# A change to a kernel

A Trainium2 kernel in raw Bass. Each change is traced through the code before it is run; then its result is given, and at the end why.

## The inputs

From the reference program:

~~~python
kernel_name = 'mk_gnn_preln_d1_gnn_r64_40eea1'
~~~

The reference program's inputs, by name, type and shape:

~~~text
x: float32 [100000, 128]
src: int32 [25000]
dst: int32 [25000]
edge_attr_64: float32 [25000, 64]
L0_gnn_msg_w1: float32 [192, 128]
L0_gnn_msg_b1: float32 [128]
L0_gnn_msg_w2: float32 [128, 128]
L0_gnn_msg_b2: float32 [128]
L0_gnn_upd_w1: float32 [256, 128]
L0_gnn_upd_b1: float32 [128]
L0_gnn_upd_w2: float32 [128, 128]
L0_gnn_upd_b2: float32 [128]
~~~

## The kernel

This version passes the check below. Parts that the changes do not touch are left out, as marked.

~~~python
import concourse.bass as bass
from concourse import mybir
from concourse.alu_op_type import AluOpType as ALU
from contextlib import ExitStack
def bass_preln_gnn(
    nc: bass.Bass,
    x: bass.AP,
    src: bass.AP,
    dst: bass.AP,
    edge_attr: bass.AP,
    msg_w1: bass.AP,
    msg_b1: bass.AP,
    msg_w2: bass.AP,
    msg_b2: bass.AP,
    upd_w1: bass.AP,
    upd_b1: bass.AP,
    upd_w2: bass.AP,
    upd_b2: bass.AP,
    out: bass.AP,
):
    f32 = mybir.dt.float32
    bf16 = mybir.dt.bfloat16
    i32 = mybir.dt.int32
    ACT = mybir.ActivationFunctionType
    AX = mybir.AxisListType
    NODES, D = x.shape
    EDGES, DE = edge_attr.shape
    EPS = 1e-5
    P = 128
    T = 16
    GN = P * T
    C = 4
    GE = P * C
    Q = T // 4
    G = -(-NODES // GN)
    LAST = G - 1
    R = 4
    QV = 2
    TV = 9
    assert 2 * DE == P and C == 4 and T == 16 and 8 < TV < 12
    assert G == -(-EDGES // GE) and LAST % R == 0
    NODE_LAST = NODES - GN
    EDGE_LAST = EDGES - GE
    CARRY_LAST = EDGE_LAST - 1 - (LAST - 1) * GE
    FAR = 1 << 20
    SQD = float(D) ** 0.5
    NT = T + 2 * C
    LN = 11
    NE = 6
    SB = 10
    SW = EDGES // SB
    FLAT = 4 * SW + (4 + SB) * GE + 2
    assert SW * SB == EDGES
    ctx = ExitStack()
    with ctx:
        def sb(name, shape, dt=f32):
            return ctx.enter_context(nc.sbuf_tensor(name, shape, dt))
        def ps(name):
            return ctx.enter_context(nc.psum_tensor(name, [P, 512], f32))
        def sem(name):
            return ctx.enter_context(nc.semaphore(name))
        mask_dram = nc.dram_tensor("mask_dram", [G, GE], bf16, kind="Internal").ap()
        src_sorted = nc.dram_tensor("src_sorted", [EDGES, 1], i32, kind="Internal").ap()
        dst_sorted = nc.dram_tensor("dst_sorted", [EDGES, 1], i32, kind="Internal").ap()
        erow_dram = nc.dram_tensor("erow_dram", [G * GE, D], f32, kind="Internal").ap()
        attr_sorted = nc.dram_tensor("attr_sorted", [EDGES, DE], f32, kind="Internal").ap()
# ... lines 67 to 71 left out
        c2_hi, c2_mid, c2_lo = (sb(n, [3, D], bf16) for n in ("c2_hi", "c2_mid", "c2_lo"))
        c2_rest, c2_rest2, c2_sum, c2_sum2 = (sb(n, [3, D]) for n in ("c2_rest", "c2_rest2", "c2_sum", "c2_sum2"))
        c2_parts = sb("c2_parts", [3, 4, D], bf16)
        ones3 = sb("ones3", [3, P], bf16)
        c2_rows = sb("c2_rows", [P, D])
        ident = sb("ident", [P, P])
        ones = sb("ones", [P, 1])
        pad = sb("pad", [1, 2])
        xin = [sb(f"xin{s}", [P, T, D]) for s in range(R)]
        y = [sb(f"y{s}", [P, T, D]) for s in range(2)]
        hT = [sb(f"hT{s}", [D, 512]) for s in range(2)]
        uT = [sb(f"uT{q}", [D, 4, P]) for q in range(Q)]
        xs = [sb(f"xs{s}", [P, C, D]) for s in range(2)]
        xd = [sb(f"xd{s}", [P, C, D]) for s in range(R)]
        ys = [sb(f"ys{s}", [P, C, D]) for s in range(2)]
        yd = [sb(f"yd{s}", [P, C, D]) for s in range(2)]
        ea = [sb(f"ea{s}", [P, C, DE]) for s in range(2)]
        mask = [sb(f"mask{s}", [P, GE], bf16) for s in range(2)]
        run = [sb(f"run{s}", [D, GE]) for s in range(2)]
        hsT, hdT, eaT = sb("hsT", [D, GE]), sb("hdT", [D, GE]), sb("eaT", [DE, GE])
        zT, mT, preT, ueT = sb("zT", [D, GE]), sb("mT", [D, GE]), sb("preT", [D, GE]), sb("ueT", [D, C, P])
# ... lines 93 to 100 left out
        DEXT = FLAT - GE - 2
# ... lines 102 to 107 left out
        far_flag = sb("far_flag", [G, 1])
        sf, df, wf = hsT[0:G, :], hdT[0:G, :], zT[0:G, :]
        same_next, bad = mT[0:G, :], preT[0:G, :]
        bad_sum = sb("bad_sum", [G, 2])
        mrow = sb("mrow", [G, GE], bf16)
        in_idx, out_idx = sb("in_idx", [P, G, 2, C], i32), sb("out_idx", [P, G, C], i32)
        g_idx = [sb(f"g_idx{s}", [P, 2, C], i32) for s in range(R)]
        o_idx = [sb(f"o_idx{s}", [P, C], i32) for s in range(R)]
        rank_col, src_col, dst_col = (o_idx[0][0:G, n:n + 1] for n in range(3))
        flags = sb("flags", [1, 2], i32)
        bT = [ps("bT0"), ps("bT1")]
        bP = [ps("bP0"), ps("bP1")]
        bO = [ps("bO0"), ps("bO1")]
        bM, bE = ps("bM"), ps("bE")
        s_x = [sem(f"s_x{s}") for s in range(R)]
        s_ea = [sem(f"s_ea{s}") for s in range(2)]
        s_src = [sem(f"s_src{s}") for s in range(2)]
        s_store = [sem(f"s_store{s}") for s in range(R)]
        s_erow = [sem(f"s_erow{s}") for s in range(R)]
        s_scat, s_back = sem("s_scat"), sem("s_back")
        s_w, s_dext, s_srow, s_mstore = sem("s_w"), sem("s_dext"), sem("s_srow"), sem("s_mstore")
        s_fill, s_ident, s_iota = sem("s_fill"), sem("s_ident"), sem("s_iota")
        s_idc, s_bad = sem("s_idc"), sem("s_bad")
        s_sorted_keys = sem("s_sorted_keys")
        s_flag_ps, s_flag = sem("s_flag_ps"), sem("s_flag")
        s_mrow, s_idf, s_idx_ps, s_idx = sem("s_mrow"), sem("s_idf"), sem("s_idx_ps"), sem("s_idx")
        s_w2t_ps, s_w2t, s_v_ps, s_v = sem("s_w2t_ps"), sem("s_w2t"), sem("s_v_ps"), sem("s_v")
        s_ln = sem("s_ln")
        s_root = sem("s_root")
        s_tiles_stats = sem("s_tiles_stats")
        s_y = sem("s_y")
        s_ye = sem("s_ye")
        s_y2, s_y3 = sem("s_y2"), sem("s_y3")
        s_rows = sem("s_rows")
        v_c2 = sem("v_c2")
        s_c2 = sem("s_c2")
        p_hT, p_ea, p_hs, p_hd = sem("p_hT"), sem("p_ea"), sem("p_hs"), sem("p_hd")
        p_pre, p_z, p_m, p_pree, p_out, p_oute = (sem(n) for n in ("p_pre", "p_z", "p_m", "p_pree", "p_out", "p_oute"))
        a_hT, a_ea, a_hs, a_hd, a_u, a_z, a_m, a_ue = (sem(n) for n in ("a_hT", "a_ea", "a_hs", "a_hd", "a_u", "a_z", "a_m", "a_ue"))
        v_run, v_pree, v_out, v_oute = sem("v_run"), sem("v_pree"), sem("v_out"), sem("v_oute")
        v_init = sem("v_init")
        r_blk, r_step, r_rank, r_row, r_scat, r_dma = (sem(n) for n in ("r_blk", "r_step", "r_rank", "r_row", "r_scat", "r_dma"))
        r_iota, r_col = sem("r_iota"), sem("r_col")
        s_gi, s_oi = sem("s_gi"), sem("s_oi")
        dst_blk = flat[0:G, 0:SW].bitcast(i32)
        pos_blk = flat[0:G, SW:2 * SW]
        cmp_a, cmp_b = flat[0:G, 2 * SW:3 * SW], flat[0:G, 3 * SW:4 * SW]
        base_f = 4 * SW
        own = flat[0:G, base_f:base_f + GE]
        own_b = flat[0:G, base_f + GE:base_f + 2 * GE]
# ... lines 158 to 160 left out
        def wait(eng, s, count):
            if not (isinstance(count, int) and count <= 0):
                eng.wait_ge(s, count)
        def filled(i, k, slots):
            return (R // slots) * i + k // slots + 1
        def node_rows(t, base):
            return t[bass.ds(base, GN), :].rearrange("(p t) d -> p t d", t=T)
        def attr_rows(t, base):
            return t[bass.ds(base, GE), :].rearrange("(p c) d -> p c d", c=C)
        def col(v):
            return v.rearrange("(n a) -> n a", a=1)
        W_LOADS = 11 * 16
        def plus_c2(eng, t):
            n = t.shape[1]
            return eng.tensor_tensor(out=t, in0=t, in1=c2_rows[:, :].rearrange("p (a d) -> p a d", a=1).to_broadcast([P, n, D]),
                                     op=ALU.add)
        block = ctx.enter_context(nc.Block())
        @block.sync
        def _(sp):
            def load_x(base, s):
                sp.dma_start(xin[s][:, :, :], node_rows(x, base)).then_inc(s_x[s], 16)
            def load_keys(d):
                mid = bass.AP(tensor=d.tensor, offset=d.offset + GE - 1, ap=[[GE, LAST - 1], [1, GE + 2]])
                sp.dma_start(dext[1:LAST, :], mid).then_inc(s_dext, 16)
                sp.dma_start(dext[0:1, 1:GE + 2], d[0:GE + 1].rearrange("(a n) -> a n", a=1)).then_inc(s_dext, 16)
                sp.dma_start(dext[LAST:G, 0:GE + 1], d[EDGE_LAST - 1:EDGES].rearrange("(a n) -> a n", a=1)).then_inc(s_dext, 16)
            def load_src(v):
                sp.dma_start(srow[0:LAST, :], v[0:LAST * GE].rearrange("(g n) -> g n", n=GE)).then_inc(s_srow, 16)
                sp.dma_start(srow[LAST:G, :], v[EDGE_LAST:EDGES].rearrange("(g n) -> g n", n=GE)).then_inc(s_srow, 16)
# ... lines 190 to 201 left out
                def attr_column(c):
                    rest = edge_attr[0:LAST * GE, :].rearrange("(g n) d -> g n d", n=GE)[:, c, :]
                    sp.dma_start(attr_row[0:LAST, :], rest).then_inc(r_row, 16)
                    sp.dma_start(attr_row[LAST:G, :], edge_attr[bass.ds(c + EDGE_LAST, 1), :]).then_inc(r_row, 16)
# ... lines 206 to 222 left out
            def load_edges(g, base, s):
                m = mask_dram[bass.ds(g, 1), :].rearrange("a n -> (a n)")
                sp.dma_start(mask[s][:, :], m.partition_broadcast(P)).then_inc(s_ea[s], 16)
                with sp.If(unsorted != 0):
                    sp.dma_start(ea[s][:, :, :], attr_rows(attr_sorted, base)).then_inc(s_ea[s], 16)
                with sp.If(unsorted == 0):
                    sp.dma_start(ea[s][:, :, :], attr_rows(edge_attr, base)).then_inc(s_ea[s], 16)
            load_edges(0, 0, 0)
            load_edges(1, GE, 1)
            def step(i, k):
                g = R * i + k
                static = isinstance(g, int)
                if not static or g + 3 <= LAST:
                    if not static or g > 0:
                        sp.wait_ge(s_store[(k - 1) % R], 16 * filled(i, k - 1, R))
                    load_x(NODE_LAST if static and g + 3 == LAST else (g + 3) * GN, (k + 3) % R)
                if not static or g + 2 <= LAST:
                    sp.wait_ge(p_ea, g + 1)
                    sp.wait_ge(v_run, g + 1)
                    load_edges(g + 2, EDGE_LAST if static and g + 2 == LAST else (g + 2) * GE, k % 2)
                sp.wait_ge(v_out, Q * (g + 1))
                sp.dma_start(node_rows(out, g * GN), xin[k % R][:, :, :]).then_inc(s_store[k % R], 16)
            def last_step():
                k = LAST % R
                last_before = (LAST - 1) % R
                sp.wait_ge(s_store[last_before], 16 * filled(0, LAST - 1, R))
                for q in range(Q):
                    sp.wait_ge(v_out, Q * LAST + q + 1)
                    sp.dma_start(node_rows(out, NODE_LAST)[:, 4 * q:4 * q + 4, :],
                                 xin[k][:, 4 * q:4 * q + 4, :]).then_inc(s_store[k], 16)
            for k in range(R):
                step(0, k)
            with sp.Fori(1, LAST // R - 1) as i:
                for k in range(R):
                    step(i, k)
            for k in range(R):
                step(LAST // R - 1, k)
            last_step()
            for k in range(R):
                sp.wait_ge(s_store[k], 16 * (LAST // R + Q * (k == 0)))
        @block.gpsimd
        def _(pool):
            def carry_wait(n=0):
                pool.tensor_tensor(out=pad[:, n:n + 1], in0=ident[0:1, 0:1], in1=ident[0:1, 0:1], op=ALU.add)
            pool.memset(dext[:, 0:1], -1).then_inc(s_fill, 1)
            pool.memset(dext[:, GE + 1:GE + 2], FAR).then_inc(s_fill, 1)
            pool.iota(gidx[:, :], pattern=[[0, 1]], base=0, channel_multiplier=1).then_inc(s_iota, 1)
            pool.memset(ident[:, :], 0.0).then_inc(s_ident, 1)
            pool.memset(ones[:, :], 1.0).then_inc(s_ident, 1)
            pool.wait_ge(s_ident, 2)
            pool.affine_select(out=ident[:, :], in_=ident[:, :], compare_op=ALU.not_equal, fill=1.0,
# ... lines 274 to 277 left out
            with pool.If(unsorted != 0):
                pool.iota(pos_blk, pattern=[[1, SW]], base=0, channel_multiplier=0,
                          allow_small_or_imprecise_dtypes=True).then_inc(r_iota, 1)
                pool.iota(own, pattern=[[1, GE]], base=0, channel_multiplier=0,
                          allow_small_or_imprecise_dtypes=True).then_inc(r_iota, 1)
                pool.wait_ge(r_rank, 1)
                pool.wait_ge(s_srow, 32)
                with pool.Fori(0, GE) as c:
                    pool.wait_ge(r_row, (c + 1) * 32)
                    pool.tensor_copy(rank_col, rank[:, bass.ds(c, 1)]).then_inc(r_col, 1)
                    pool.tensor_copy(src_col, srow[:, bass.ds(c, 1)]).then_inc(r_col, 1)
                    pool.tensor_copy(dst_col, dext[:, bass.ds(c + 1, 1)]).then_inc(r_col, 1)
                    pool.wait_ge(r_col, 3 * (c + 1))
                    carry_wait()
                    off = bass.IndirectOffsetOnAxis(rank_col, 0)
                    pool.indirect_dma_start(attr_sorted, off, attr_row, None).then_inc(r_scat, 16)
                    pool.indirect_dma_start(src_sorted, off, src_col, None).then_inc(r_scat, 16)
                    pool.indirect_dma_start(dst_sorted, off, dst_col, None).then_inc(r_scat, 16)
                    pool.wait_ge(r_scat, (c + 1) * 48)
                    carry_wait(1)
            def indices(g, r):
                pool.tensor_copy(g_idx[r][:, :, :], in_idx[:, bass.ds(g, 1), :, :].rearrange("p a n c -> p (a n) c")).then_inc(s_gi, 1)
            def gather(n, t, s, r):
                for c in range(C):
                    pool.indirect_dma_start(t[:, c, :], None, x,
                                            bass.IndirectOffsetOnAxis(g_idx[r][:, n, c:c + 1], 0)).then_inc(s_src[s], 16)
            def row_indices(g, s):
                pool.tensor_copy(o_idx[s][:, :], out_idx[:, g, :]).then_inc(s_oi, 1)
                pool.wait_ge(s_oi, g + 1)
                carry_wait()
            def scatter(s, done):
                for c in range(C):
                    pool.indirect_dma_start(out, bass.IndirectOffsetOnAxis(o_idx[s][:, c:c + 1], 0),
                                            xd[s][:, c, :], None,
                                            bounds_check=NODES - 1, oob_is_err=False).then_inc(done, 16)
            pool.wait_ge(s_idx, 2)
            indices(0, 0)
            indices(1, 1)
            pool.wait_ge(s_gi, 2)
            for k in range(2):
                gather(0, xs[k], k, k)
                gather(1, xd[k], k, k)
            pool.wait_ge(s_idx, 3)
            pool.wait_ge(s_w, W_LOADS)
            pool.wait_ge(s_flag, 2)
            late = pool.value_load(flags[0:1, 1:2])
            def step(i, k):
                g = R * i + k
                static = isinstance(g, int)
                if not static or g + 2 <= LAST:
                    indices(g + 2, (k + 2) % R)
                    pool.wait_ge(s_ye, 2 * g + 1)
                    pool.wait_ge(s_gi, g + 3)
                    carry_wait()
                    gather(0, xs[k % 2], k % 2, (k + 2) % R)
                    if not static or g >= 2:
                        pool.wait_ge(s_erow[(k - 2) % R], C * 16 * filled(i, k - 2, R))
                pool.wait_ge(s_ye, 2 * (g + 1))
                plus_c2(pool, xd[k % R][:, :, :]).then_inc(s_rows, 1)
                if not static or g + 2 <= LAST:
                    gather(1, xd[(k + 2) % R], k % 2, (k + 2) % R)
                if not static or g > 0:
                    p = (k - 1) % R
                    pool.wait_ge(v_oute, g)
                    pool.wait_ge(s_store[p], 16 * filled(i, k - 1, R))
                    row_indices(g - 1, p)
                    with pool.If(late == 0):
                        scatter(p, s_erow[p])
                    with pool.If(late != 0):
                        for c in range(C):
                            pool.dma_start(erow_dram[bass.ds((g - 1) * GE + c * P, P), :],
                                           xd[p][:, c, :]).then_inc(s_erow[p], 16)
            for k in range(R):
                step(0, k)
            with pool.Fori(1, LAST // R - 1) as i:
                for k in range(R):
                    step(i, k)
            for k in range(R):
                step(LAST // R - 1, k)
            step(LAST // R, 0)
            pool.wait_ge(v_oute, G)
            row_indices(LAST, 0)
            pool.wait_ge(s_store[0], 16 * (LAST // R + Q))
            for k in range(R):
                pool.wait_ge(s_erow[k], C * 16 * (LAST // R))
            scatter(0, s_scat)
            pool.wait_ge(s_scat, 16 * C)
            with pool.If(late != 0):
                with pool.Fori(0, LAST) as g:
                    pool.tensor_copy(o_idx[0][:, :], out_idx[:, g, :]).then_inc(s_oi, 1)
                    for c in range(C):
                        pool.dma_start(xd[0][:, c, :], erow_dram[bass.ds(g * GE + c * P, P), :]).then_inc(s_back, 16)
                    pool.wait_ge(s_back, 16 * C * (g + 1))
                    pool.wait_ge(s_oi, G + g + 1)
                    carry_wait()
                    scatter(0, s_scat)
                    pool.wait_ge(s_scat, 16 * C * (g + 2))
                    carry_wait(1)
        @block.scalar
        def _(act):
            def relu_scaled(o, i):
                return nc.scalar.activation(o, i, ACT.Relu, scale=SQD)
            def norm_tiles(s, r, js):
                for j in js:
                    last = nc.scalar.activation(y[s][:, j, :], xin[r][:, j, :], ACT.Identity,
                                                scale=rstd[s][:, j:j + 1], bias=shift[s][:, j:j + 1])
                    if j == 3 * T // 4 - 1:
                        last.then_inc(s_y2, 1)
                    if j == T - 1:
                        last.then_inc(s_y3, 1)
            def norm_edges(s, r, js):
                for j in js:
                    t, tile, k = (xs[s], ys, j) if j < C else (xd[r], yd, j - C)
                    last = nc.scalar.activation(tile[s][:, k, :], t[:, k, :], ACT.Identity,
                                                scale=rstd[s][:, T + j:T + j + 1], bias=shift[s][:, T + j:T + j + 1])
                    if k == C - 1:
                        last.then_inc(s_ye, 1)
            act.wait_ge(s_dext, 48)
            for t, v in ((W2, msg_w2), (U1b, upd_w1[D:2 * D, :]), (b2, col(msg_b2)), (b1, col(msg_b1)), (c1, col(upd_b1)),
                         (W1a, msg_w1[0:D, :]), (W1b, msg_w1[D:D + DE, :]), (U1a, upd_w1[0:D, :]), (U2, upd_w2),
                         (c2, upd_b2.partition_broadcast(3)), (c2_rows, upd_b2.partition_broadcast(P))):
                act.dma_start(t[:, :], v).then_inc(s_w, 16)
            def root(chain, j=slice(0, NT)):
                act.wait_ge(s_ln, LN * chain + 6)
                nc.scalar.activation(st_root[:, j], st_v[:, j], ACT.Sqrt).then_inc(s_root, 1)
# ... lines 403 to 405 left out
            act.wait_ge(s_v_ps, 1)
            nc.scalar.activation(V[:, :], bE[:, 0:D], ACT.Copy).then_inc(s_v, 1)
            nc.scalar.activation(vb[:, :], bE[:, D:D + 1], ACT.Copy).then_inc(s_v, 1)
            act.wait_ge(s_v, 2)
            act.wait_ge(s_w, W_LOADS)
            act.wait_ge(p_hT, 1)
            relu_scaled(hT[0][:, :], bT[0][:, :]).then_inc(a_hT, 1)
# ... lines 413 to 417 left out
            def evac_u(g, k):
                act.wait_ge(p_pre, Q * g + k + 1)
                nc.scalar.activation(uT[k][:, :, :].rearrange("d c p -> d (c p)"), bP[0][:, :], ACT.Relu,
                                     bias=c1[:, 0:1]).then_inc(a_u, 1)
# ... lines 422 to 474 left out
        @block.vector
        def _(dve):
            nc.vector.memset(run[1][:, :], 0.0).then_inc(v_init, 1)
            nc.vector.memset(ones3[:, :], 1.0).then_inc(v_init, 1)
            def stats(r, js):
                for j in js:
                    t, k = (xin[r], j) if j < T else (xs[r % 2], j - T) if j < T + C else (xd[r], j - T - C)
                    last = nc.vector.bn_stats(st[:, j, :], t[:, k, :])
                return last
            dve.wait_ge(s_dext, 48)
            dve.wait_ge(s_fill, 2)
            nc.vector.tensor_tensor(out=bad[:, :], in0=d_cur, in1=d_next, op=ALU.is_gt).then_inc(s_idc, 1)
            dve.wait_ge(s_idc, 1)
            nc.vector.reduce_sum(bad_sum[:, 0:1], bad[:, :], axis=AX.X).then_inc(s_bad, 1)
            dve.wait_ge(s_flag_ps, 1)
            nc.vector.tensor_copy(flags[0:1, 0:1], bE[0:1, 0:1]).then_inc(s_flag, 1)
            dve.wait_ge(s_flag, 1)
            unsorted = dve.value_load(flags[0:1, 0:1])
            with dve.If(unsorted != 0):
                dve.wait_ge(r_iota, 2)
                dve.wait_ge(s_iota, 1)
                nc.vector.tensor_copy(df[:, :], d_cur).then_inc(r_dma, 1)
                nc.vector.tensor_scalar(bound[:, :], gidx[:, :], float(GE), float(EDGE_LAST), ALU.mult, ALU.min).then_inc(r_dma, 1)
                dve.wait_ge(r_dma, 2)
                nc.vector.tensor_scalar(own, own, bound[:, 0:1], None, ALU.add).then_inc(r_dma, 1)
                dve.wait_ge(r_dma, 3)
                for b in range(SB):
# ... lines 502 to 504 left out
                    def count_column(c):
                        n = c * 4 + b * 4 * GE
                        wait(dve, r_step, n)
                        nc.vector.tensor_scalar(cmp_a, dst_blk, df[:, bass.ds(c, 1)], 32768.0, ALU.subtract, ALU.mult).then_inc(r_step, 1)
                        dve.wait_ge(r_step, n + 1)
                        nc.vector.scalar_tensor_tensor(out=cmp_b, in0=cmp_a, scalar=own_b[:, bass.ds(c, 1)], in1=pos_blk,
                                                       op0=ALU.subtract, op1=ALU.add).then_inc(r_step, 1)
                        dve.wait_ge(r_step, n + 2)
                        nc.vector.tensor_scalar(cmp_a, cmp_b, 0.0, None, ALU.is_lt).then_inc(r_step, 1)
                        dve.wait_ge(r_step, n + 3)
                        nc.vector.reduce_sum(part[:, b, bass.ds(c, 1)], cmp_a, axis=AX.X).then_inc(r_step, 1)
# ... lines 516 to 524 left out
            V_ = nc.vector
# ... lines 526 to 529 left out
            def index_table(n, t, bank):
                dve.wait_ge(s_idx_ps, n + 1)
                V_.tensor_copy(t.rearrange("p g c -> p c g"),
                               bank[:, 0:C * G].rearrange("p (c g) -> p c g", c=C)).then_inc(s_idx, 1)
            index_table(0, in_idx[:, :, 0, :], bT[0])
            index_table(1, in_idx[:, :, 1, :], bT[1])
            V_.tensor_scalar(bound[:, :], gidx[:, :], float(GN), float(GN), ALU.mult, ALU.add).then_inc(s_idc, 1)
            V_.tensor_scalar(lastg[:, :], gidx[:, :], float(LAST), float(FAR), ALU.is_equal, ALU.mult).then_inc(s_idc, 1)
            dve.wait_ge(s_idc, 4)
            V_.tensor_scalar(bound[:, :], bound[:, :], float(NODE_LAST), lastg[:, 0:1], ALU.min, ALU.add).then_inc(s_idc, 1)
            dve.wait_ge(s_idf, 2)
            V_.scalar_tensor_tensor(out=wf[:, :], in0=same_next[:, :], scalar=float(FAR), in1=df[:, :],
                                    op0=ALU.mult, op1=ALU.add).then_inc(s_idf, 1)
            dve.wait_ge(s_idc, 5)
            V_.tensor_scalar(bad[:, :], df[:, :], bound[:, 0:1], None, ALU.is_ge).then_inc(s_idc, 1)
            dve.wait_ge(s_idc, 6)
            V_.reduce_sum(bad_sum[:, 1:2], bad[:, :], axis=AX.X).then_inc(s_bad, 1)
            index_table(2, out_idx[:, :, :], bP[0])
            dve.wait_ge(s_flag_ps, 2)
            V_.tensor_copy(flags[0:1, 1:2], bO[1][0:1, 0:1]).then_inc(s_flag, 1)
            def ln_variance(chain, s, j=slice(0, NT)):
                n = LN * chain
                dve.wait_ge(s_tiles_stats, 1 if j.stop == T else 2 * chain)
                V_.tensor_tensor(out=st_dif[:, j], in0=st[:, j, 1], in1=st[:, j, 4], op=ALU.subtract).then_inc(s_ln, 1)
                V_.scalar_tensor_tensor(out=st_q[:, j], in0=st[:, j, 2], scalar=float(D) * EPS, in1=st[:, j, 5],
                                        op0=ALU.add, op1=ALU.add).then_inc(s_ln, 1)
                V_.tensor_tensor(out=st_sum[:, j], in0=st[:, j, 1], in1=st[:, j, 4], op=ALU.add).then_inc(s_ln, 1)
                dve.wait_ge(s_ln, n + 1)
                V_.tensor_tensor(out=st_dd[:, j], in0=st_dif[:, j], in1=st_dif[:, j], op=ALU.mult).then_inc(s_ln, 1)
                dve.wait_ge(s_ln, n + 3)
                V_.tensor_scalar(mean[s][:, j], st_sum[:, j], 0.5, None, ALU.mult).then_inc(s_ln, 1)
                dve.wait_ge(s_ln, n + 4)
                V_.scalar_tensor_tensor(out=st_v[:, j], in0=st_dd[:, j], scalar=float(D) / 4, in1=st_q[:, j],
                                        op0=ALU.mult, op1=ALU.add).then_inc(s_ln, 1)
            def ln_inverse(chain, j=slice(0, NT)):
                dve.wait_ge(s_root, chain + 1)
                V_.reciprocal(st_r[:, j], st_root[:, j]).then_inc(s_ln, 1)
            def ln_newton1(chain, j=slice(0, NT)):
                dve.wait_ge(s_ln, LN * chain + 7)
                V_.scalar_tensor_tensor(out=st_dd[:, j], in0=st_r[:, j], scalar=-0.5, in1=st_r[:, j],
                                        op0=ALU.mult, op1=ALU.mult).then_inc(s_ln, 1)
            def ln_newton2(chain, j=slice(0, NT)):
                dve.wait_ge(s_ln, LN * chain + 8)
                V_.tensor_tensor(out=st_q[:, j], in0=st_dd[:, j], in1=st_v[:, j], op=ALU.mult).then_inc(s_ln, 1)
            def ln_rstd(chain, s, j=slice(0, NT)):
                dve.wait_ge(s_ln, LN * chain + 9)
                V_.scalar_tensor_tensor(out=rstd[s][:, j], in0=st_q[:, j], scalar=1.5, in1=st_r[:, j],
                                        op0=ALU.add, op1=ALU.mult).then_inc(s_ln, 1)
            def ln_shift(chain, s, j=slice(0, NT)):
                dve.wait_ge(s_ln, LN * chain + 10)
                V_.scalar_tensor_tensor(out=shift[s][:, j], in0=mean[s][:, j], scalar=-1.0, in1=rstd[s][:, j],
                                        op0=ALU.mult, op1=ALU.mult).then_inc(s_ln, 1)
            def with_c2(g, r):
                dve.wait_ge(s_y, (Q - 1) * g + QV)
                dve.wait_ge(s_w, W_LOADS)
                plus_c2(nc.vector, xin[r][:, 0:4 * QV, :]).then_inc(v_c2, 1)
            def norm_tile(s, r, k):
                return V_.tensor_scalar(y[s][:, k, :], xin[r][:, k, :], mean[s][:, k:k + 1], rstd[s][:, k:k + 1],
                                        ALU.subtract, ALU.mult)
            def norm(g, r, q, start=None):
                s = r % 2
                start = 4 * q if start is None else start
                for k in range(start, min(4 * q + 4, TV)):
                    last = norm_tile(s, r, k)
                last.then_inc(s_y, 1)
# ... lines 595 to 637 left out
            def add_out(g, r, q):
                dve.wait_ge(p_out, Q * g + q + 1)
                if q == 0:
                    dve.wait_ge(v_c2, g + 1)
                if q >= 2:
                    dve.wait_ge((s_y2, s_y3)[q - 2], g + 1)
                o = xin[r][:, 4 * q:4 * q + 4, :].rearrange("p t d -> p (t d)")
                V_.tensor_tensor(out=o, in0=bO[q % 2][:, :], in1=o, op=ALU.add).then_inc(v_out, 1)
            def group(i, k):
                g, s = R * i + k, k % 2
                more = not isinstance(g, int) or g < LAST
                if more:
                    nxt = (k + 1) % R
                    dve.wait_ge(s_x[nxt], 16 * filled(i, k + 1, R))
                    dve.wait_ge(s_ln, LN * (g + 2))
                    stats(nxt, range(T)).then_inc(s_tiles_stats, 1)
                    dve.wait_ge(s_src[1 - s], 2 * C * 16 * filled(i, k + 1, 2))
                    stats(nxt, range(T, NT)).then_inc(s_tiles_stats, 1)
                    wait(dve, s_ye, 2 * g)
                    wait(dve, s_y, (Q - 1) * g)
                    wait(dve, s_y3, g)
                add_out(g, k % R, 0)
                if more:
                    ln_variance(g + 2, 1 - s)
                dve.wait_ge(a_m, g + 1)
                wait(dve, v_run, g)
                dve.wait_ge(s_ea[s], 32 * filled(i, k, 2))
                last_col = CARRY_LAST if isinstance(g, int) and g == LAST else GE - 1
                V_.tensor_tensor_scan(run[s][:, :], mask[s][:, :], mT[:, :], run[1 - s][:, last_col:last_col + 1],
                                      ALU.mult, ALU.add).then_inc(v_run, 1)
                if more:
                    ln_inverse(g + 2)
# ... lines 670 to 688 left out
                    norm(g + 1, (k + 1) % R, 2)
                    with_c2(g + 1, (k + 1) % R)
                add_out(g, k % R, 2)
                if not more:
                    add_out(g, k % R, 3)
                dve.wait_ge(p_oute, g + 1)
                dve.wait_ge(s_rows, g + 1)
                o = xd[k % R][:, :, :]
                V_.tensor_tensor(out=o, in0=bE[:, :].rearrange("p (c d) -> p c d", c=C), in1=o, op=ALU.add).then_inc(v_oute, 1)
                if more:
                    add_out(g, k % R, 3)
            dve.wait_ge(v_init, 1)
            for k in range(R):
# ... lines 702 to 707 left out
        def _(pe):
            mm = nc.tensor.matmul
            pe.wait_ge(s_ident, 3)
            pe.wait_ge(s_bad, 1)
            mm(bE[0:1, 0:1], bad_sum[:, 0:1], ones[0:G, 0:1], start=True, stop=True).then_inc(s_flag_ps, 1)
            for n, (t, bank) in enumerate(((sf, bT[0]), (df, bT[1]), (wf, bP[0]))):
                pe.wait_ge(s_idf, n + 1)
                for c in range(C):
                    last = nc.tensor.transpose(bank[:, c * G:(c + 1) * G],
                                               t[:, :].rearrange("g (p c) -> g c p", c=C)[:, c, :], ident[0:G, 0:G])
                last.then_inc(s_idx_ps, 1)
            pe.wait_ge(s_bad, 2)
            mm(bO[1][0:1, 0:1], bad_sum[:, 1:2], ones[0:G, 0:1], start=True, stop=True).then_inc(s_flag_ps, 1)
            pe.wait_ge(s_w, W_LOADS)
            nc.tensor.transpose(bM[:, 0:D], W2[:, :], ident[:, :]).then_inc(s_w2t_ps, 1)
            pe.wait_ge(s_w2t, 1)
            pe.wait_ge(s_flag, 1)
            mm(bE[:, 0:D], W2T[:, :], U1b[:, :], start=True, stop=True)
            mm(bE[:, D:D + 1], U1b[:, :], b2[:, 0:1], start=True, stop=True).then_inc(s_v_ps, 1)
            def transposed(bank, tiles):
                for k, t in enumerate(tiles):
                    last = nc.tensor.transpose(bank[:, k * P:(k + 1) * P], t, ident[:, :])
                return last
            def quarter(s, q):
                return [y[s][:, k, :] for k in range(4 * q, 4 * q + 4)]
            def update(g, k, h):
                pe.wait_ge(a_hT, Q * g + k + 1)
                mm(bP[0][:, :], U1a[:, :], h[:, :], start=True, stop=True).then_inc(p_pre, 1)
            def bias(bank, g):
                if isinstance(g, int) and g == 0:
                    pe.wait_ge(s_c2, 8)
                    pe.wait_ge(v_init, 2)
                mm(bank[:, :], ones3[:, :], c2_parts[:, :, :].rearrange("n a d -> n (a d)"), start=True, stop=False)
            def output(bank, u, biased):
                for c in range(4):
                    last = mm(bank[:, c * D:(c + 1) * D], u[:, c, :], U2[:, :], start=not biased, stop=not biased or c == 3)
                return last
            pe.wait_ge(s_idx, 3)
            pe.wait_ge(s_y, 1)
            transposed(bT[0], quarter(0, 0)).then_inc(p_hT, 1)
            pe.wait_ge(s_v, 2)
            pe.wait_ge(s_flag, 2)
            def group(i, k):
                g, s = R * i + k, k % 2
                more = not isinstance(g, int) or g < LAST
                pe.wait_ge(s_y, (Q - 1) * g + 2)
                wait(pe, a_hT, Q * g)
                pe.wait_ge(s_ea[s], 32 * filled(i, k, 2))
                wait(pe, a_m, g)
                transposed(bT[1], quarter(s, 1)).then_inc(p_hT, 1)
                transposed(bM, [ea[s][:, c:c + 2, :].rearrange("p c d -> p (c d)") for c in range(0, C, 2)]).then_inc(p_ea, 1)
                wait(pe, a_u, Q * g)
                update(g, 0, hT[0])
                pe.wait_ge(s_ye, 2 * g + 1)
                pe.wait_ge(a_hT, Q * g + 1)
                transposed(bT[0], [ys[s][:, c, :] for c in range(C)]).then_inc(p_hs, 1)
                pe.wait_ge(s_y, (Q - 1) * g + 3)
                pe.wait_ge(s_y2, g + 1)
# ... lines 766 to 778 left out
                pe.wait_ge(a_z, g + 1)
                mm(bM[:, :], V[:, :], zT[:, :], start=True, stop=True).then_inc(p_m, 1)
                pe.wait_ge(a_hd, g + 1)
                mm(bP[1][:, :], U1a[:, :], hdT[:, :], start=True, stop=True).then_inc(p_pree, 1)
                pe.wait_ge(a_u, Q * g + 2)
                update(g, 2, hT[0])
                pe.wait_ge(s_y3, g + 1)
                transposed(bT[1], quarter(s, 3)).then_inc(p_hT, 1)
                output(bO[1], uT[1], False).then_inc(p_out, 1)
                pe.wait_ge(v_out, Q * g + 1)
                bias(bO[0], g)
                pe.wait_ge(a_u, Q * g + 3)
                update(g, 3, hT[1])
                output(bO[0], uT[2], True).then_inc(p_out, 1)
                if more:
                    pe.wait_ge(s_y, (Q - 1) * g + 4)
                    transposed(bT[0], quarter(1 - s, 0)).then_inc(p_hT, 1)
                def update_edges():
                    wait(pe, v_oute, g)
                    pe.wait_ge(a_ue, g + 1)
                    output(bE, ueT, False).then_inc(p_oute, 1)
                if more:
                    update_edges()
                pe.wait_ge(v_out, Q * g + 2)
                bias(bO[1], g)
                pe.wait_ge(a_u, Q * g + 4)
                output(bO[1], uT[3], True).then_inc(p_out, 1)
                if not more:
                    update_edges()
# ... lines 808 to 813 left out
_INS = ['x', 'src', 'dst', 'edge_attr_64', 'L0_gnn_msg_w1', 'L0_gnn_msg_b1', 'L0_gnn_msg_w2', 'L0_gnn_msg_b2',
        'L0_gnn_upd_w1', 'L0_gnn_upd_b1', 'L0_gnn_upd_w2', 'L0_gnn_upd_b2']
def kernel(**inputs):
# ... lines 817 to 822 left out
    for name in _INS:
        a = _np.ascontiguousarray(inputs[name])
        arrays[f"in_{name}_dram"] = a
        args.append(nc.dram_tensor(f"in_{name}_dram", a.shape, _mybir.dt.from_np(a.dtype), kind="ExternalInput").ap())
    x = arrays["in_x_dram"]
    args.append(nc.dram_tensor("out_dram", x.shape, _mybir.dt.from_np(x.dtype), kind="ExternalOutput").ap())
# ... lines 829 to 832 left out
~~~

## The check

Each version is built for the chip and then run in the instruction-level simulator with its race detector on. The run must end, and the outputs must be finite and agree with the reference within bounds. A version can fail by a data race, a semaphore race, a deadlock, NaN or inf, wrong values, a read of memory that it has not written, or a refusal by the build. The simulator fills memory that was never written with NaN and refuses most reads of bytes that still belong to an earlier tile.

## Change 1, to the kernel above

~~~diff
--- before.py
+++ after.py
@@ -37,6 +37,7 @@
     R = 4
     QV = 2
     TV = 9
+    AHEAD = 2
     assert 2 * DE == P and C == 4 and T == 16 and 8 < TV < 12
     assert G == -(-EDGES // GE) and LAST % R == 0
     NODE_LAST = NODES - GN
@@ -75,13 +76,13 @@
         ones3 = sb("ones3", [3, P], bf16)
         c2_rows = sb("c2_rows", [P, D])
         ident = sb("ident", [P, P])
-        ones = sb("ones", [P, 1])
+        ones = sb("ones", [P, P])
         pad = sb("pad", [1, 2])
         xin = [sb(f"xin{s}", [P, T, D]) for s in range(R)]
         y = [sb(f"y{s}", [P, T, D]) for s in range(2)]
         hT = [sb(f"hT{s}", [D, 512]) for s in range(2)]
         uT = [sb(f"uT{q}", [D, 4, P]) for q in range(Q)]
-        xs = [sb(f"xs{s}", [P, C, D]) for s in range(2)]
+        xs = [sb(f"xs{s}", [P, C, D]) for s in range(R)]
         xd = [sb(f"xd{s}", [P, C, D]) for s in range(R)]
         ys = [sb(f"ys{s}", [P, C, D]) for s in range(2)]
         yd = [sb(f"yd{s}", [P, C, D]) for s in range(2)]
@@ -111,9 +112,10 @@
         bad_sum = sb("bad_sum", [G, 2])
         mrow = sb("mrow", [G, GE], bf16)
         in_idx, out_idx = sb("in_idx", [P, G, 2, C], i32), sb("out_idx", [P, G, C], i32)
-        g_idx = [sb(f"g_idx{s}", [P, 2, C], i32) for s in range(R)]
-        o_idx = [sb(f"o_idx{s}", [P, C], i32) for s in range(R)]
-        rank_col, src_col, dst_col = (o_idx[0][0:G, n:n + 1] for n in range(3))
+        row_idx = sb("row_idx", [P, G, C], i32)
+        o_idx = sb("o_idx", [P, C], i32)
+        rank_col, src_col, dst_col = (o_idx[0:G, n:n + 1] for n in range(3))
+        skip = sb("skip", [P, 1])
         flags = sb("flags", [1, 2], i32)
         bT = [ps("bT0"), ps("bT1")]
         bP = [ps("bP0"), ps("bP1")]
@@ -121,10 +123,11 @@
         bM, bE = ps("bM"), ps("bE")
         s_x = [sem(f"s_x{s}") for s in range(R)]
         s_ea = [sem(f"s_ea{s}") for s in range(2)]
-        s_src = [sem(f"s_src{s}") for s in range(2)]
+        s_src = [sem(f"s_src{s}") for s in range(R)]
         s_store = [sem(f"s_store{s}") for s in range(R)]
-        s_erow = [sem(f"s_erow{s}") for s in range(R)]
-        s_scat, s_back = sem("s_scat"), sem("s_back")
+        s_keep = [sem(f"s_keep{s}") for s in range(R)]
+        s_scat = [sem(f"s_scat{s}") for s in range(R)]
+        s_late, s_back = sem("s_late"), sem("s_back")
         s_w, s_dext, s_srow, s_mstore = sem("s_w"), sem("s_dext"), sem("s_srow"), sem("s_mstore")
         s_fill, s_ident, s_iota = sem("s_fill"), sem("s_ident"), sem("s_iota")
         s_idc, s_bad = sem("s_idc"), sem("s_bad")
@@ -138,7 +141,6 @@
         s_y = sem("s_y")
         s_ye = sem("s_ye")
         s_y2, s_y3 = sem("s_y2"), sem("s_y3")
-        s_rows = sem("s_rows")
         v_c2 = sem("v_c2")
         s_c2 = sem("s_c2")
         p_hT, p_ea, p_hs, p_hd = sem("p_hT"), sem("p_ea"), sem("p_hs"), sem("p_hd")
@@ -148,7 +150,7 @@
         v_init = sem("v_init")
         r_blk, r_step, r_rank, r_row, r_scat, r_dma = (sem(n) for n in ("r_blk", "r_step", "r_rank", "r_row", "r_scat", "r_dma"))
         r_iota, r_col = sem("r_iota"), sem("r_col")
-        s_gi, s_oi = sem("s_gi"), sem("s_oi")
+        s_skip, s_oi = sem("s_skip"), sem("s_oi")
         dst_blk = flat[0:G, 0:SW].bitcast(i32)
         pos_blk = flat[0:G, SW:2 * SW]
         cmp_a, cmp_b = flat[0:G, 2 * SW:3 * SW], flat[0:G, 3 * SW:4 * SW]
@@ -229,9 +231,15 @@
                     sp.dma_start(ea[s][:, :, :], attr_rows(edge_attr, base)).then_inc(s_ea[s], 16)
             load_edges(0, 0, 0)
             load_edges(1, GE, 1)
+            def keep_rows(g, s):
+                sp.wait_ge(v_oute, g + 1)
+                sp.dma_start(erow_dram[bass.ds(g * GE, GE), :].rearrange("(p c) d -> p c d", c=C),
+                             xd[s][:, :, :]).then_inc(s_keep[s], 16)
             def step(i, k):
                 g = R * i + k
                 static = isinstance(g, int)
+                if not static or g > 0:
+                    keep_rows(g - 1, (k - 1) % R)
                 if not static or g + 3 <= LAST:
                     if not static or g > 0:
                         sp.wait_ge(s_store[(k - 1) % R], 16 * filled(i, k - 1, R))
@@ -245,6 +253,7 @@
             def last_step():
                 k = LAST % R
                 last_before = (LAST - 1) % R
+                keep_rows(LAST - 1, last_before)
                 sp.wait_ge(s_store[last_before], 16 * filled(0, LAST - 1, R))
                 for q in range(Q):
                     sp.wait_ge(v_out, Q * LAST + q + 1)
@@ -258,6 +267,7 @@
             for k in range(R):
                 step(LAST // R - 1, k)
             last_step()
+            keep_rows(LAST, LAST % R)
             for k in range(R):
                 sp.wait_ge(s_store[k], 16 * (LAST // R + Q * (k == 0)))
         @block.gpsimd
@@ -295,83 +305,53 @@
                     pool.indirect_dma_start(dst_sorted, off, dst_col, None).then_inc(r_scat, 16)
                     pool.wait_ge(r_scat, (c + 1) * 48)
                     carry_wait(1)
-            def indices(g, r):
-                pool.tensor_copy(g_idx[r][:, :, :], in_idx[:, bass.ds(g, 1), :, :].rearrange("p a n c -> p (a n) c")).then_inc(s_gi, 1)
-            def gather(n, t, s, r):
+            def gather(n, t, g):
                 for c in range(C):
                     pool.indirect_dma_start(t[:, c, :], None, x,
-                                            bass.IndirectOffsetOnAxis(g_idx[r][:, n, c:c + 1], 0)).then_inc(s_src[s], 16)
-            def row_indices(g, s):
-                pool.tensor_copy(o_idx[s][:, :], out_idx[:, g, :]).then_inc(s_oi, 1)
-                pool.wait_ge(s_oi, g + 1)
-                carry_wait()
-            def scatter(s, done):
+                                            bass.IndirectOffsetOnAxis(in_idx[:, g, n, c:c + 1], 0)).then_inc(s_src[g % R], 16)
+            def scatter(g):
                 for c in range(C):
-                    pool.indirect_dma_start(out, bass.IndirectOffsetOnAxis(o_idx[s][:, c:c + 1], 0),
-                                            xd[s][:, c, :], None,
-                                            bounds_check=NODES - 1, oob_is_err=False).then_inc(done, 16)
+                    pool.indirect_dma_start(out, bass.IndirectOffsetOnAxis(row_idx[:, g, c:c + 1], 0), xd[g % R][:, c, :], None,
+                                            bounds_check=NODES - 1, oob_is_err=False).then_inc(s_scat[g % R], 16)
             pool.wait_ge(s_idx, 2)
-            indices(0, 0)
-            indices(1, 1)
-            pool.wait_ge(s_gi, 2)
-            for k in range(2):
-                gather(0, xs[k], k, k)
-                gather(1, xd[k], k, k)
-            pool.wait_ge(s_idx, 3)
-            pool.wait_ge(s_w, W_LOADS)
+            for g in range(AHEAD):
+                gather(0, xs[g % R], g)
+                gather(1, xd[g % R], g)
+            pool.wait_ge(s_idx, 4)
+            for g in range(G):
+                n, old = g + AHEAD, g + AHEAD - R
+                if n < G:
+                    if old >= 0:
+                        pool.wait_ge(s_ye, 2 * old + 1)
+                    gather(0, xs[n % R], n)
+                    if old >= 0:
+                        pool.wait_ge(s_scat[n % R], 16 * C * (old // R + 1))
+                        pool.wait_ge(s_keep[n % R], 16 * (old // R + 1))
+                    gather(1, xd[n % R], n)
+                if g > 0:
+                    pool.wait_ge(v_oute, g)
+                    pool.wait_ge(s_store[(g - 1) % R], 16 * ((g - 1) // R + 1))
+                    scatter(g - 1)
+            pool.wait_ge(v_oute, G)
+            pool.wait_ge(s_store[LAST % R], 16 * (LAST // R + Q))
+            scatter(LAST)
+            for k in range(R):
+                pool.wait_ge(s_scat[k], 16 * C * (LAST // R + (k == 0)))
             pool.wait_ge(s_flag, 2)
             late = pool.value_load(flags[0:1, 1:2])
-            def step(i, k):
-                g = R * i + k
-                static = isinstance(g, int)
-                if not static or g + 2 <= LAST:
-                    indices(g + 2, (k + 2) % R)
-                    pool.wait_ge(s_ye, 2 * g + 1)
-                    pool.wait_ge(s_gi, g + 3)
+            with pool.If(late != 0):
+                for k in range(R):
+                    pool.wait_ge(s_keep[k], 16 * (LAST // R + (k == 0)))
+                with pool.Fori(0, G) as g:
+                    pool.tensor_copy(o_idx[:, :], out_idx[:, g, :]).then_inc(s_oi, 1)
+                    pool.dma_start(xd[0][:, :, :], erow_dram[bass.ds(g * GE, GE), :].rearrange("(p c) d -> p c d", c=C)).then_inc(s_back, 16)
+                    pool.wait_ge(s_back, 16 * (g + 1))
+                    pool.wait_ge(s_oi, g + 1)
                     carry_wait()
-                    gather(0, xs[k % 2], k % 2, (k + 2) % R)
-                    if not static or g >= 2:
-                        pool.wait_ge(s_erow[(k - 2) % R], C * 16 * filled(i, k - 2, R))
-                pool.wait_ge(s_ye, 2 * (g + 1))
-                plus_c2(pool, xd[k % R][:, :, :]).then_inc(s_rows, 1)
-                if not static or g + 2 <= LAST:
-                    gather(1, xd[(k + 2) % R], k % 2, (k + 2) % R)
-                if not static or g > 0:
-                    p = (k - 1) % R
-                    pool.wait_ge(v_oute, g)
-                    pool.wait_ge(s_store[p], 16 * filled(i, k - 1, R))
-                    row_indices(g - 1, p)
-                    with pool.If(late == 0):
-                        scatter(p, s_erow[p])
-                    with pool.If(late != 0):
-                        for c in range(C):
-                            pool.dma_start(erow_dram[bass.ds((g - 1) * GE + c * P, P), :],
-                                           xd[p][:, c, :]).then_inc(s_erow[p], 16)
-            for k in range(R):
-                step(0, k)
-            with pool.Fori(1, LAST // R - 1) as i:
-                for k in range(R):
-                    step(i, k)
-            for k in range(R):
-                step(LAST // R - 1, k)
-            step(LAST // R, 0)
-            pool.wait_ge(v_oute, G)
-            row_indices(LAST, 0)
-            pool.wait_ge(s_store[0], 16 * (LAST // R + Q))
-            for k in range(R):
-                pool.wait_ge(s_erow[k], C * 16 * (LAST // R))
-            scatter(0, s_scat)
-            pool.wait_ge(s_scat, 16 * C)
-            with pool.If(late != 0):
-                with pool.Fori(0, LAST) as g:
-                    pool.tensor_copy(o_idx[0][:, :], out_idx[:, g, :]).then_inc(s_oi, 1)
                     for c in range(C):
-                        pool.dma_start(xd[0][:, c, :], erow_dram[bass.ds(g * GE + c * P, P), :]).then_inc(s_back, 16)
-                    pool.wait_ge(s_back, 16 * C * (g + 1))
-                    pool.wait_ge(s_oi, G + g + 1)
-                    carry_wait()
-                    scatter(0, s_scat)
-                    pool.wait_ge(s_scat, 16 * C * (g + 2))
+                        pool.indirect_dma_start(out, bass.IndirectOffsetOnAxis(o_idx[:, c:c + 1], 0), xd[0][:, c, :], None,
+                                                bounds_check=NODES - 1, oob_is_err=False).then_inc(s_late, 16)
+                    pool.wait_ge(s_late, 16 * C * (g + 1))
                     carry_wait(1)
         @block.scalar
         def _(act):
@@ -387,7 +367,7 @@
                         last.then_inc(s_y3, 1)
             def norm_edges(s, r, js):
                 for j in js:
-                    t, tile, k = (xs[s], ys, j) if j < C else (xd[r], yd, j - C)
+                    t, tile, k = (xs[r], ys, j) if j < C else (xd[r], yd, j - C)
                     last = nc.scalar.activation(tile[s][:, k, :], t[:, k, :], ACT.Identity,
                                                 scale=rstd[s][:, T + j:T + j + 1], bias=shift[s][:, T + j:T + j + 1])
                     if k == C - 1:
@@ -478,7 +458,7 @@
             nc.vector.memset(ones3[:, :], 1.0).then_inc(v_init, 1)
             def stats(r, js):
                 for j in js:
-                    t, k = (xin[r], j) if j < T else (xs[r % 2], j - T) if j < T + C else (xd[r], j - T - C)
+                    t, k = (xin[r], j) if j < T else (xs[r], j - T) if j < T + C else (xd[r], j - T - C)
                     last = nc.vector.bn_stats(st[:, j, :], t[:, k, :])
                 return last
             dve.wait_ge(s_dext, 48)
@@ -547,6 +527,10 @@
             index_table(2, out_idx[:, :, :], bP[0])
             dve.wait_ge(s_flag_ps, 2)
             V_.tensor_copy(flags[0:1, 1:2], bO[1][0:1, 0:1]).then_inc(s_flag, 1)
+            V_.tensor_scalar(skip[:, :], bO[1][:, 0:1], 1.0, float(FAR), ALU.min, ALU.mult).then_inc(s_skip, 1)
+            dve.wait_ge(s_skip, 1)
+            V_.tensor_scalar(row_idx[:, :, :].rearrange("p g c -> p c g"),
+                             bP[0][:, 0:C * G].rearrange("p (c g) -> p c g", c=C), skip[:, 0:1], None, ALU.add).then_inc(s_idx, 1)
             def ln_variance(chain, s, j=slice(0, NT)):
                 n = LN * chain
                 dve.wait_ge(s_tiles_stats, 1 if j.stop == T else 2 * chain)
@@ -651,7 +635,7 @@
                     dve.wait_ge(s_x[nxt], 16 * filled(i, k + 1, R))
                     dve.wait_ge(s_ln, LN * (g + 2))
                     stats(nxt, range(T)).then_inc(s_tiles_stats, 1)
-                    dve.wait_ge(s_src[1 - s], 2 * C * 16 * filled(i, k + 1, 2))
+                    dve.wait_ge(s_src[nxt], 2 * C * 16 * filled(i, k + 1, R))
                     stats(nxt, range(T, NT)).then_inc(s_tiles_stats, 1)
                     wait(dve, s_ye, 2 * g)
                     wait(dve, s_y, (Q - 1) * g)
@@ -692,7 +676,6 @@
                 if not more:
                     add_out(g, k % R, 3)
                 dve.wait_ge(p_oute, g + 1)
-                dve.wait_ge(s_rows, g + 1)
                 o = xd[k % R][:, :, :]
                 V_.tensor_tensor(out=o, in0=bE[:, :].rearrange("p (c d) -> p c d", c=C), in1=o, op=ALU.add).then_inc(v_oute, 1)
                 if more:
@@ -717,7 +700,7 @@
                                                t[:, :].rearrange("g (p c) -> g c p", c=C)[:, c, :], ident[0:G, 0:G])
                 last.then_inc(s_idx_ps, 1)
             pe.wait_ge(s_bad, 2)
-            mm(bO[1][0:1, 0:1], bad_sum[:, 1:2], ones[0:G, 0:1], start=True, stop=True).then_inc(s_flag_ps, 1)
+            mm(bO[1][:, 0:1], ones[0:G, :], bad_sum[:, 1:2], start=True, stop=True).then_inc(s_flag_ps, 1)
             pe.wait_ge(s_w, W_LOADS)
             nc.tensor.transpose(bM[:, 0:D], W2[:, :], ident[:, :]).then_inc(s_w2t_ps, 1)
             pe.wait_ge(s_w2t, 1)
@@ -742,7 +725,7 @@
                 for c in range(4):
                     last = mm(bank[:, c * D:(c + 1) * D], u[:, c, :], U2[:, :], start=not biased, stop=not biased or c == 3)
                 return last
-            pe.wait_ge(s_idx, 3)
+            pe.wait_ge(s_idx, 4)
             pe.wait_ge(s_y, 1)
             transposed(bT[0], quarter(0, 0)).then_inc(p_hT, 1)
             pe.wait_ge(s_v, 2)
@@ -795,8 +778,9 @@
                     transposed(bT[0], quarter(1 - s, 0)).then_inc(p_hT, 1)
                 def update_edges():
                     wait(pe, v_oute, g)
+                    bias(bE, g)
                     pe.wait_ge(a_ue, g + 1)
-                    output(bE, ueT, False).then_inc(p_oute, 1)
+                    output(bE, ueT, True).then_inc(p_oute, 1)
                 if more:
                     update_edges()
                 pe.wait_ge(v_out, Q * g + 2)
~~~

### Trace

1. Hunks in order.
- `AHEAD = 2`; `ones` widens to [P, P]; `xs` goes from 2 to R=4 slots.
- `g_idx` and the four `o_idx` slots go; `row_idx` [P,G,C], one `o_idx` and `skip` [P,1] come. `rank_col`, `src_col`, `dst_col` alias the single `o_idx`.
- `s_src` has R slots; `s_erow` and `s_rows` go; `s_keep`[R], `s_scat`[R], `s_late`, `s_skip` come.
- SP gains `keep_rows`: xd slot to `erow_dram`.
- The Pool loop is unrolled, with direct index reads, an unconditional `scatter` and a late redo over all G groups.
- ACT and DVE index `xs[r]`; DVE writes `skip` and `row_idx`, fourth `s_idx`; the `s_src` wait changes; the `s_rows` wait goes.
- PE: flag matmul into `bO[1][:, 0:1]`, `s_idx` 4, `bias(bE, g)` before the edge output.

2. Shapes of the flag matmul. The stationary `ones[0:G, :]` is [G,128] and the moving `bad_sum[:, 1:2]` is [G,1], so the output is [128,1]: the late count on every partition. `pool.memset(ones[:, :], 1.0)` fills the widened tile, and PE has passed `pe.wait_ge(s_ident, 3)`. The first flag matmul still uses column 0. The operands are legal.

3. `skip` = min(count, 1)·FAR, thus 0 or 2^20. DVE reads it after `dve.wait_ge(s_skip, 1)`. `row_idx` takes its one tensor input from `bP[0]`, and the pointer scalar is fp32. The largest value is dst + 2·2^20, below 2^24, hence exact. The destination is SBUF int32. Every column of `row_idx` is written by one instruction over all g, c, so no unwritten index is read.

4. Can PE overwrite `bP[0]` or `bO[1]` while DVE reads them? `pe.wait_ge(s_idx, 4)` stands before the first quarter transpose, and the fourth increment is on the `row_idx` instruction, which is behind `skip` through `s_skip`. Is there a cycle? `s_idx` 4 needs `s_flag_ps` 2, issued by PE before that wait. No cycle.

5. Pool gathers. The first four sets read `in_idx[:, g, n, c:c+1]` after `s_idx` 2, the two DVE tables. At g=0: n=2, old=-2, gather to `xs[2]`, `xd[2]`, never used before. g=1: n=3, then scatter(0) after `v_oute` 1. g=2: n=4, old=0; `s_ye` 1 (xs[0] normalised), `s_scat[0]` 64, `s_keep[0]` 16, then `xd[0]`. Scatter(0) was issued at g=1, so 64 can be reached. g=LAST-2: n=LAST, old=LAST-4, counts 64·(LAST/4) and 16·(LAST/4). For g=LAST-1 and LAST there is no gather.

6. Who else reads `xs[old]`? DVE `stats` precedes the ACT normalisation through the root chain. For `xd[old]`, the readers are statistics, normalisation, the residual add, scatter and keep; the last two have waits, and both follow `v_oute`. Closed.

7. `s_src` counts: each group puts 8·16=128 on slot g%4. DVE in group(i,k) waits `s_src[nxt]` for 128·(i + (k+1)//4 + 1). k=3, i=0: slot 0, 256, group 4. Correct. Can group g+4 fill g's count? Its gather starts only after `s_ye` of group g, which follows DVE's wait. The first group's wait is left out; slot 0 with 128 suits either definition.

8. The removed `s_rows` wait. It ordered ACT's read of `xd` before DVE's in-place add. What replaces it? DVE waits `p_oute` g+1; PE reaches that only past `pe.wait_ge(a_hd, g + 1)`, whose data come from `yd`. The exact PE wait on `s_ye` is in lines left out (766 to 778), but hdT of this group cannot exist without it. The pool's own write is gone, so nothing else needs the semaphore.

9. Is c2 still added to edge rows once? `plus_c2(pool, ...)` is removed, and `bias(bE, g)` writes all 4·D=512 columns with start=True. `output(bE, ueT, True)` then uses start=False everywhere, stop on c=3. By the Trainium skill's PSUM page the first matmul clears the bits over the bank, and the rest accumulate. For g=0, `bias` waits `s_c2` 8 and `v_init` 2. The bank's former reader is DVE's residual (`wait(pe, v_oute, g)`) and, at the start, ACT's V copies (`s_v` 2). The bias now precedes `a_ue`; does an unseen use of `bE` lie between? `a_hd` is already waited. Values stay correct.

10. SP: `keep_rows(g-1)` waits `v_oute` g. SP had already passed `v_out` Q·g, and DVE issues that group's edge add before `add_out(..., 3)`, so no new block arises. Last group: `keep_rows(LAST)` comes after all stores and needs `v_oute` G, which DVE issues last. `s_keep` totals are 16·(LAST/4), plus 16 for slot 0, matching Pool's waits.

11. Late path. `xd[0]` is reused after all `s_scat` and `s_keep` waits. Store and reload use the same `(p c)` layout. Each trip waits `s_back`, `s_oi`, then `s_late` 64·(g+1) and `carry_wait(1)` before overwriting. `s_oi` now starts at 0 and matches g+1. Earlier scatters had indices of at least 2^20, above `NODES - 1`, so were dropped. All node stores have been waited for by then.

12. Scatter against node stores. Without late rows, group g-1 touches rows below min(g·GN, NODE_LAST). Pool waited in turn for stores 0..g-1, and store g covers other rows. Ordered or disjoint.

13. Scatter against scatter. The old code waited for every `s_erow` before the last scatter; the new one waits only `v_oute` G and `s_store[LAST % R]`. Group LAST starts at `EDGE_LAST`, and `CARRY_LAST` shows it may overlap group LAST-1. If EDGES is not a multiple of GE and late is 0, both scatters write some equal `out` rows, and the DMA page says one queue does not order two DMAs. scatter(LAST-1)'s semaphore is read only after scatter(LAST) is issued. This is a real gap on paper. The values are the same sums (run carried from CARRY_LAST), so the result is right in either order. With late rows nothing is written by either. Whether the gap is met depends on EDGES, on the drawn dst and on how the detector views rows written through indices; a full-tensor view would already object to scatter(g-1) beside store g.

14. Space. With 4·D=512, D=128: `xs` grows 4096 B, `ones` 508 B, and `row_idx` 16·G B, less the old index slots. The total cannot be formed, since the lines around `flat` are left out.

15. Weighing. Indices, counts, bank hand-overs and the bias hold. The riskiest new access is the direct overwrite of `xd[n % R]`, closed by the `s_scat` and `s_keep` waits. The one open place is scatter(LAST) beside scatter(LAST-1), a possible race on equal rows with equal values, dependent on data. The forecast is a pass, with a data race as the main alternative.

Verdict before the run: it passes the check (chance of passing: 66 in 100).

### Result

The version failed with a data race.

~~~text
RaceCondition: Single-core race (core 0)
WRITE(out_dram) without proper synchronization with prior op WRITE(out_dram) that updates s_scat3 to 720, but this WRITE only waited on s_scat3 >= 704. Both are SDMA packets (numbered per (queue, engine) ring, over the whole run, in the order their producers registered them): prior is packet #580 on SWDGE queue 0 (qPoolDynamic) engine 10; current is packet #584 on SWDGE queue 0 (qPoolDynamic) engine 0: different SDMA engines of one queue, and nothing but a waited semaphore orders packets across engines. Remedy: wait the earlier DMA's semaphore before issuing the later one, or keep every packet [cut]
Prior Instruction I-2568 :  PL DMACopy out=[dt.float32@out_dram_set:[[128, 100000], [1, 128]]] in=[dt.float32@xd3_set:[[512, 128], [1, 128]], dt.int32@row_idx_set+188:[[196, 128], [1, 1]], R[Pool_val_99999_2566]] queue=qPoolDynamic mode=Copy oob_is_err=False cce_op=AluOpType.bypass single_packet=False ant_dge_precooked=False  update:S[s_scat3]+=16
Current Instruction I-2582 :  PL DMACopy out=[dt.float32@out_dram_set:[[128, 100000], [1, 128]]] in=[dt.float32@xd0_set:[[512, 128], [1, 128]], dt.int32@row_idx_set+192:[[196, 128], [1, 1]], R[Pool_val_99999_2580]] queue=qPoolDynamic mode=Copy oob_is_err=False cce_op=AluOpType.bypass single_packet=False ant_dge_precooked=False  update:S[s_scat0]+=16
~~~

## Trying a fix

Step 13 found it. The prior write, `row_idx_set+188`, is group 47, c=0, raising `s_scat3` from 704 to 720; the current one, `+192`, is scatter(LAST), group 48. Pool's last `s_scat[3]` wait covered eleven groups, 704. It must wait for twelve, 64·12=768.

~~~diff
--- before.py
+++ after.py
@@ -335,4 +335,5 @@
             pool.wait_ge(v_oute, G)
             pool.wait_ge(s_store[LAST % R], 16 * (LAST // R + Q))
+            pool.wait_ge(s_scat[(LAST - 1) % R], 16 * C * ((LAST - 1) // R + 1))
             scatter(LAST)
             for k in range(R):
~~~

All four DMAs of scatter(LAST - 1) land before scatter(LAST) is issued. With LAST 48 the count is 768, all of it already issued, so no deadlock arises. EDGE_LAST lies beyond (LAST-1)·GE, so only groups 47 and 48 share edges; earlier groups end other runs. No space is added. A fault in the late path or at the end could still be hidden, but its waits recount correctly. Chance of passing: 88 in 100.

The patched version failed with a semaphore race.

~~~text
SemaphoreRace: The program ends on core 0 but no engine of the core is ordered after these semaphore increments. Wait for each on core 0 before the program ends (a plain Pool drain also waits for Pool's own DMAs):
  semaphore $114 s_keep0: SP (I-517) (incremented it to 208)
~~~

### A second try, on top of the first

The first cause was right: the race between scatters is gone, and a fault it hid now shows. Semaphore `s_keep0` reaches 208 by an SP increment, instruction I-517. With LAST 48, slot 0 keeps groups 0, 4 to 48, thirteen DMAs, 16·13=208. The thirteenth is `keep_rows(LAST, LAST % R)`, which the change issues after `last_step()`. Pool's loop waits `s_keep[0]` only up to 192, at g=46, and its full wait stands inside `pool.If(late != 0)`, so with late 0 no engine waits for 208. SP's closing loop waits only `s_store`. A repair can wait unconditionally for the final count. SP's closing loop is the place: SP issues these DMAs and stores nothing later. Slots 1 to 3 end at 192 and lack a direct final wait too, so the same line covers all slots.

~~~diff
--- before.py
+++ after.py
@@ -271,4 +271,5 @@
             for k in range(R):
                 sp.wait_ge(s_store[k], 16 * (LAST // R + Q * (k == 0)))
+                sp.wait_ge(s_keep[k], 16 * (LAST // R + (k == 0)))
         @block.gpsimd
         def _(pool):
~~~

SP now ends after counts 208, 192, 192 and 192, whichever way the branch goes. Every counted DMA has been issued before the loop, so the wait cannot deadlock, and the counts equal those in Pool's late branch, whose own waits stay. The message named only `s_keep0`, and no space is added. What remains is a value difference or a fault in the late path, neither of which the recount suggests. Chance of passing: 91 in 100.

The patched version passed the check.

The runs confirm both faults: the race is gone after the first patch, the end-of-program fault after the second. The late path and a chip are not shown. Both waits are cures; scatter(LAST) no longer overlaps scatter(LAST - 1). The first try's "its waits recount correctly" holds for the counts of the late path but not for the end of the program: slot 0's final `s_keep` wait was conditional. The first try's claim that earlier groups end other runs rests on `same_next`, whose computation is in lines left out; the passing run agrees with it. Pool could wait outside its `If` instead. No run shows that slots 1 to 3 need the new wait.

## Why change 1 failed

The deciding rule is in the message and in the Trainium skill's page on DMA: a waited completion semaphore orders packets across SDMA engines, and sharing a queue does not. Before the change, `pool.wait_ge(s_erow[k], C * 16 * (LAST // R))` stood before the last scatter.

The second message gives its own rule: some engine must be ordered after each DMA increment before the program ends, on whichever branch runs.

On a chip the order is open too. The code carries the run from `CARRY_LAST`, so both writers hold the same sum up to rounding, and harm to values is unlikely (not run).

The trace in hindsight. Step 13 found the exact pair: "scatter(LAST-1)'s semaphore is read only after scatter(LAST) is issued". It also named the removed `s_erow` waits. The error came in the weighing, in steps 13 and 15. Equal values were allowed to soften a race, although the check lists races apart from wrong values, and the overlap was left as a matter of data.

The printed code leaned strongly towards overlap. A separate `CARRY_LAST` is needed only if it differs from GE-1, and `assert SW * SB == EDGES` makes EDGES a multiple of 10, so no overlap would require a multiple of 2560. With G = 49 from the message, 49·512 = 25088 is not a multiple of 10, so the last two groups certainly share edges. Whether they write a common row still depends on a run ending among those edges, and the message reports that one was written.

Step 13's doubt about a full-tensor view should have pointed the other way. The earlier kernel passed with scatters beside node stores, so the checker likely compares the rows really written. The patched version also leaves scatters 46 and 47 unordered and passes.

Step 10 counted `s_keep` but missed that with `late` equal to 0 nothing waits for its final stores. The second run reported this for slot 0.

To carry over. When a change removes completion waits before a clamped last block, check whether that block rewrites rows of the block before it. Two unordered DMA writes to the same rows are a race even when they carry equal values. Check also that, whichever branches are taken, some engine is ordered after each DMA semaphore's last increment before the program ends.
